# A change to a kernel

A Trainium2 kernel in raw Bass. Each change is traced through the code before it is run; then its result is given, and at the end why.

## The inputs

The reference program's inputs, by name, type and shape:

~~~text
x: float32 [12500, 64]
src: int32 [212500]
dst: int32 [212500]
edge_attr_16: float32 [212500, 16]
L0_gnn_enc_W: float32 [64, 64]
L0_gnn_enc_b: float32 [64]
L0_gnn_msg_W1: float32 [3, 144, 64]
L0_gnn_msg_b1: float32 [3, 64]
L0_gnn_msg_W2: float32 [3, 64, 64]
L0_gnn_msg_b2: float32 [3, 64]
L0_gnn_gru_Wih: float32 [3, 64, 192]
L0_gnn_gru_Whh: float32 [3, 64, 192]
L0_gnn_gru_bih: float32 [3, 192]
L0_gnn_gru_bhh: float32 [3, 192]
L0_gnn_ro_W1: float32 [64, 64]
L0_gnn_ro_b1: float32 [64]
L0_gnn_ro_W2: float32 [64, 64]
L0_gnn_ro_b2: float32 [64]
~~~

## The kernel

This version passes the check below. Parts that the changes do not touch are left out, as marked.

~~~python
import concourse.bass as bass
from concourse import mybir
from contextlib import ExitStack
F32 = mybir.dt.float32
BF16 = mybir.dt.bfloat16
I32 = mybir.dt.int32
U32 = mybir.dt.uint32
ALU = mybir.AluOpType
ACT = mybir.ActivationFunctionType
AX = mybir.AxisListType
LAYERS = 3
HID = 64
EDGE_DIM = 16
NODES = 12500
EDGES = 212500
EDGE_TILES = 8
STEP = EDGE_TILES * 128
STEPS = -(-EDGES // STEP)
WINDOW = 96
KEDGE = WINDOW + 1 + EDGE_DIM
GROUP = 4
GROUPS = STEPS // GROUP
BLOCKS = 2
RUN = EDGE_TILES // BLOCKS
PAIR = 2 * HID
HOT = WINDOW + 2
LOADS = 16 * (1 + GROUP)
LOOP_STEPS = 8
LOOPS = STEPS // LOOP_STEPS
CHUNK = 468
CPART = CHUNK // 4
CHUNKS = -(-NODES // CHUNK)
LOOPED = CHUNKS - 1
HALF = LOOP_STEPS // 2
NPAD = CHUNKS * CHUNK
NWIN = NPAD + WINDOW
MAX_PASSES = NODES // WINDOW + 1
LAST_NODES = NODES - (CHUNKS - 1) * CHUNK
LAST_PARTS = -(-LAST_NODES // 8) * 2
NLAST = (CHUNKS - 1) * CHUNK + LAST_PARTS * 4
GATHER_SLOTS = LOOP_STEPS
LAST_EDGES = EDGES - (STEPS - 1) * STEP
LAST_TILES = -(-LAST_EDGES // 128)
LAST_ROWS = LAST_EDGES - (LAST_TILES - 1) * 128
assert STEPS == GROUP * GROUPS and LAST_TILES == RUN + 1
SHORT = 16 * (EDGE_TILES - LAST_TILES)
CREDIT = GATHER_SLOTS
ROW_SLOTS = 4
PAIRS = CHUNKS // 2
X_PIECES = [(0, 1), (1, 4), (4, 9), (9, 14)]
ENC_PAIRS = PAIRS + 1
RANGES_AFTER = 10
WEIGHTS = 16
ONES = 6
assert CHUNKS == 2 * PAIRS + 1 and LOOPED == LOOPS
GRU_OPS = 6
NORM_OPS = 9
EPS = 1e-5
def build(nc, io):
    with ExitStack() as ctx:
        def sb(name, shape, dt=F32):
            return ctx.enter_context(nc.sbuf_tensor(name, shape, dt))
        def sem(name):
            return ctx.enter_context(nc.semaphore(name))
        p_tab = [nc.dram_tensor(f"p_tab{l}", [NPAD, HID], F32).ap() for l in range(LAYERS)]
        q_tab = [nc.dram_tensor(f"q_tab{l}", [NWIN, HID], F32).ap() for l in range(LAYERS)]
        rel_tab = nc.dram_tensor("rel_tab", [STEPS // 2, 2 * BLOCKS * 128], F32).ap()
        ident = sb("ident", [128, 128], BF16)
        zeros = sb("zeros", [128, CHUNK])
        iota_i = sb("iota_i", [128, HOT], I32)
        iota_f = sb("iota_f", [128, HOT])
# ... lines 72 to 91 left out
        bias_in = sb("bias_in", [HID, LAYERS])
# ... lines 93 to 100 left out
        masks = rel[:].rearrange("p s t -> p (s t)").bitcast(BF16).rearrange("p (b j g) -> p b j g", j=2, g=RUN)
# ... lines 102 to 116 left out
        state = sb("state", [128, NWIN])
# ... lines 118 to 124 left out
        hot_all = [sb(f"hot{s}", [128, GROUP * BLOCKS, HOT]) for s in range(2)]
# ... lines 126 to 135 left out
        both = pre_all[:].rearrange("p s g f -> p (s g f)")
# ... lines 137 to 146 left out
        zr = sb("zr", [128, CHUNK])
        n_hi = sb("n_hi", [128, CHUNK])
        zdiff = sb("zdiff", [128, CHUNK])
# ... lines 150 to 152 left out
        rn, npre, diff = n_hi[0:HID, :], zdiff[0:HID, :], h_next[0:HID, :]
# ... lines 154 to 157 left out
        x_rows = sb("x_rows", [CPART, 4, HID])
        y = sb("y", [CPART, 4, HID])
        yc = sb("yc", [CPART, 4, HID])
        ysq = sb("ysq", [CPART, 4, HID])
        ysum = sb("ysum", [CPART, 4])
        ymean = sb("ymean", [CPART, 4])
# ... lines 164 to 168 left out
        bank = [ctx.enter_context(nc.psum_tensor(f"bank{i}", [128, 512], F32)) for i in range(5)]
        iota_ps = bank[0][:, 0:WINDOW]
        sum_ps = bank[1]
        zr_ps, n_ps, pq_ps = bank[2], bank[3], bank[4]
        hott_ps = ctx.enter_context(nc.psum_tensor("hott_ps", [128, STEP], BF16))
        pre_ps = [ctx.enter_context(nc.psum_tensor(f"pre_ps{s}", [128, EDGE_TILES, HID], F32)) for s in range(2)]
        edge_ps = [pre_ps[s].rearrange("p g f -> p (g f)") for s in range(2)]
        low_ps, high_ps = (edge_ps[s][:, 0:STEPS] for s in range(2))
        apart_ps = hott_ps[:].bitcast(F32)[:, 0:1]
        node_ps = [bank[0][:, 0:BLOCKS * PAIR], hott_ps[:].bitcast(F32)[:, 0:BLOCKS * PAIR]]
        fold_ps = sum_ps[:, 0:WINDOW]
        count_ps = sum_ps[0:33, 128:128 + WINDOW + 1]
        consts = sem("consts")
        dst_in = sem("dst_in")
        steps_in = sem("steps_in")
        weights_in = sem("weights_in")
        extremes = sem("extremes")
        reduced = sem("reduced")
        ranges_ps = sem("ranges_ps")
        setup = sem("setup")
        vw_ps = sem("vw_ps")
# ... lines 190 to 207 left out
        hot_t_made = sem("hot_t_made")
        mixed = sem("mixed")
        with_edge = sem("with_edge")
        joined = sem("joined")
        masked = sem("masked")
        folded = sem("folded")
        spread_out = sem("spread_out")
        kept = sem("kept")
        counted = sem("counted")
        enc_in = sem("enc_in")
        x_in = [sem(f"x_in{q}") for q in range(len(X_PIECES))]
        w1_ps = sem("w1_ps")
        w1_sb = sem("w1_sb")
        enc_projected = sem("enc_projected")
        enc_staged = sem("enc_staged")
        stored = [sem(f"stored{s}") for s in range(2)]
        idx_in = [sem(f"idx_in{h}") for h in range(2)]
        edge_in = [sem(f"edge_in{s}") for s in range(2)]
        pace = sem("pace")
# ... lines 227 to 245 left out
        gru = sem("gru")
        n_ready = sem("n_ready")
# ... lines 248 to 254 left out
        norm = sem("norm")
        sd_ready = sem("sd_ready")
        out_done = sem("out_done")
        def done(k):
            return k + (CREDIT + 1)
        def slot_free(k, slots=2):
            return k + (CREDIT + 1 - slots)
        def single_free(k):
            return k + CREDIT
        def arrivals(k, s, each, slots=2):
            return (k - s) * (each // slots) + each
        def cols(c):
            return bass.ds(c * CHUNK, CHUNK)
        def before(l, c):
            return c + l * CHUNKS
        def stored_before(l, c):
            return 32 * (c + CHUNKS * l + ENC_PAIRS // 2)
        def all_stored(eng, l):
            eng.wait_ge(stored[0], 32 * (CHUNKS * l + ENC_PAIRS // 2))
            if l == 0:
                eng.wait_ge(stored[1], 32 * (ENC_PAIRS // 2))
        def enc_rows(table, i):
            rows = table.rearrange("(c p j) f -> p c (j f)", p=CPART, j=4)
            return rows[:, i::ENC_PAIRS]
        def settle(eng):
            eng.sem_inc(pace, 1)
        def load_flags(eng):
            eng.wait_ge(windows, 1)
            return (eng.value_load(flags[0:1, 0:1], min_val=1, max_val=MAX_PASSES),
                    eng.value_load(flags[0:1, 1:2], min_val=0, max_val=STEPS + MAX_PASSES))
        def run_slow(eng, l, passes, lead=None, front=None, back=None, trail=None, chunk_begin=None,
# ... lines 286 to 288 left out
            def part(what, i, k, g, j):
                if what:
                    n = i * LOOP_STEPS + j
                    what(l, n, k + n, (g[0] + n, g[1]), j % GATHER_SLOTS)
            def round_of_steps(i, k, g, first=False, final=False):
                for j in range(LOOP_STEPS):
                    if j + 2 < LOOP_STEPS or not final:
                        part(lead, i, k, g, j + 2)
                    if j + 1 < LOOP_STEPS or not final:
                        part(front, i, k, g, j + 1)
                    if j or not first:
                        part(trail, i, k, g, j - 1)
                    part(back, i, k, g, j)
# ... lines 302 to 323 left out
        def chunk_stages(m):
            i, j = m // LOOP_STEPS, m % LOOP_STEPS
            if i == 0:
                return []
            if i < LOOPS - 1:
                return [(i - 1, j)]
            return [(i - 1 + j // HALF, 2 * (j % HALF)), (i - 1 + j // HALF, 2 * (j % HALF) + 1)]
        def last_of(l, c):
            return l * STEPS + (8 * c + 7 if c < LOOPS - 1 else STEPS - HALF - 1 if c == LOOPS - 1 else STEPS - 1)
        def group_bases(eng, kind, g):
            return nc.values_load_multi_w_load_instructions(
                base_i[0:1, GROUP * g:GROUP * (g + 1)], engines=(kind,), min_val=0, max_val=NODES,
                skip_runtime_bounds_check_because="base_i is a destination, at most NODES")[1]
        def parts(c):
            return LAST_PARTS if isinstance(c, int) and c == CHUNKS - 1 else CPART
        def chunk_rows(table, c, n=CPART):
            rows = table.rearrange("(c p j) f -> c p j f", p=CPART, j=4)
            return rows[bass.ds(c, 1), 0:n].rearrange("o p j f -> (o p) j f")
        enc_ps_of = [(sum_ps, zr_ps), (n_ps, pq_ps)]
        def pq_view(ps, n=CPART):
            return ps[0:n, :].rearrange("p (j t f) -> p j t f", j=4, t=2)
# ... lines 345 to 370 left out
            def lead(l, m, k, g, s):
                if s % HALF == 0:
                    h = s // HALF
                    sp.wait_ge(added, done(k) - (HALF + 1))
                    settle(sp)
                    sp.dma_start(idx[h][:], io["src"][:, bass.ds(m, HALF), :]).then_inc(idx_in[h], 16)
            def front(l, m, k, g, s):
                s = s % 2
                if isinstance(m, int) and m == 0:
                    all_stored(sp, l)
                sp.wait_ge(combined, slot_free(k))
                settle(sp)
                sp.dma_start(pick[s][WINDOW + 1:KEDGE, :].rearrange("f (t p) -> f t p", p=128),
                             io["edge_k"][bass.ds(m, 1)].rearrange("o (t f) p -> f (o t) p", f=EDGE_DIM)).then_inc(edge_in[s], 16)
                base = sp.value_load(base_i[0:1, bass.ds(m, 1)], min_val=0, max_val=NODES)
                sp.dma_start(source[0:WINDOW, l, s, :], q_tab[l][bass.ds(base, WINDOW), :]).then_inc(edge_in[s], 16)
            def end_pass(l, w, k):
                sp.sem_inc(pass_read, 1)
                sp.wait_ge(windows, (passes + 1) * l + w + 2)
                settle(sp)
            def end_passes(l):
                sp.wait_ge(windows, (passes + 1) * (l + 1) + 1)
                settle(sp)
            def chunk_begin(l, c):
                pass
            def chunk_stage(l, j, c, last):
                if l == LAYERS - 1 and j == 2:
                    sp.wait_ge(norm, c * NORM_OPS + 1)
                    settle(sp)
                    sp.dma_start(x_rows[0:parts(c)], chunk_rows(io["x_pad"], c, parts(c))).then_inc(xr_in, 16)
# ... lines 401 to 403 left out
            def group_inputs(n, g):
                if n >= 2:
                    sp.wait_ge(mixed, GROUP * (n - 1))
                sp.dma_start(attrs[n % 2], io["edge_k"][GROUP * g:GROUP * (g + 1)].rearrange("s q p -> q s p")).then_inc(edges_in[n % 2], 16)
                wide = GROUP * BLOCKS * 128
                row = rel_tab.rearrange("p e -> (p e)")[wide * g:wide * (g + 1)]
                sp.dma_start(hot_rows[n % 2][0:WINDOW, :], row.unsqueeze(0).to_broadcast([WINDOW, wide])).then_inc(rows_in[n % 2], 16)
            def group_windows(l, n, g):
                bases = group_bases(sp, mybir.EngineType.SP, g)
                for j in range(GROUP):
                    here = q_tab[l][bass.ds(bases[j], WINDOW), :]
                    pairs = bass.AP(here.tensor, here.offset, [[HID, WINDOW], [1, PAIR]])
                    sp.dma_start(windows_sb[0:WINDOW, GROUP * (n % 2) + j, :], pairs).then_inc(edges_in[n % 2], 16)
            def fast_rows(c):
                if c:
                    sp.wait_ge(norm, (c - 1) * NORM_OPS + 1)
                sp.dma_start(x_rows[0:parts(c)], chunk_rows(io["x_pad"], c, parts(c))).then_inc(xr_in, 16)
# ... lines 421 to 476 left out
            def lead(l, m, k, g, s):
                h = s // HALF
                if s % HALF == 0:
                    pool.wait_ge(idx_in[h], arrivals(k, s, 16, LOOP_STEPS))
                pool.wait_ge(added, slot_free(k, GATHER_SLOTS))
                settle(pool)
                short = isinstance(m, int) and m == STEPS - 1
                for t in range(LAST_TILES if short else EDGE_TILES):
                    rows = LAST_ROWS if short and t == LAST_TILES - 1 else 128
                    pool.indirect_dma_start(
                        out=p_src[s][0:rows, t, :], out_offset=None, in_=p_tab[l][0:NODES, :],
                        in_offset=bass.IndirectOffsetOnAxis(ap=idx[h][0:rows, s % HALF, t:t + 1], axis=0)).then_inc(gathered[s], 16)
            def end_pass(l, w, k):
                pool.wait_ge(added, done(k))
                settle(pool)
                each = 16 * EDGE_TILES * STEPS // GATHER_SLOTS
                pool.inc_swdge_sem(gathered, [each] * (GATHER_SLOTS - 1) + [each - SHORT], mode="sub")
                pool.sem_inc(pass_read, 1)
# ... lines 495 to 552 left out
            def lead(l, m, k, g, s):
                s = s % 2
                pe.wait_ge(hot_t_ready, done(k))
                pe.wait_ge(pick_ready, single_free(k))
                for g in range(EDGE_TILES):
                    last = nc.tensor.transpose(hott_ps[0:WINDOW, g * 128:(g + 1) * 128], hot_t[s][:, g, :], ident[:])
                last.then_inc(flipped, 1)
            def front(l, m, k, g, s):
                s = s % 2
                pe.wait_ge(pick_ready, done(k))
                pe.wait_ge(edge_in[s], arrivals(k, s, 32))
                pe.wait_ge(added, slot_free(k))
                for g in range(EDGE_TILES):
                    last = nc.tensor.matmul(pre_ps[s][:, g, :], pick[s][0:KEDGE, g * 128:(g + 1) * 128],
                                            source[0:KEDGE, l, s, :], start=True, stop=True)
                last.then_inc(combined, 1)
            def back(l, m, k, g, s):
                s = s % 2
                pe.wait_ge(hot_ready, done(k))
                pe.wait_ge(msg_ready, done(k))
                pe.wait_ge(summed, single_free(k))
                for g in range(EDGE_TILES):
                    last = nc.tensor.matmul(sum_ps[0:HID + 1, 0:WINDOW], msg[s][:, g, :], hot[s][:, g, :],
                                            start=(g == 0), stop=(g == EDGE_TILES - 1))
                last.then_inc(scattered, 1)
            def chunk_begin(l, c):
                n, w = before(l, c), 4 * parts(c)
                pe.wait_ge(chunk_h_in, n + 1)
                if l == LAYERS - 1:
                    pe.wait_ge(hid_ready, c + 1)
                if l == 0:
                    settle(pe)
                    nc.tensor.matmul(n_ps[HID:128, 0:w], enc_w[HID:128, :], chunk[HID:128, 0:w],
                                     start=True, stop=True).then_inc(enc_ps, 1)
                    pe.wait_ge(enc_h, c + 1)
                for ps, g in ((zr_ps, 0), (n_ps, 2 * HID)):
                    nc.tensor.matmul(ps[:, 0:w], gate_w[HID:128, l, g:g + 128], chunk[HID:128, 0:w], start=True, stop=False)
# ... lines 590 to 630 left out
            def spread_step(k):
                l, n, s = k // STEPS, k // GROUP, k % GROUP
                pe.wait_ge(folded, k + 1)
                if l == 0:
                    parts_of = [(b, j) for b in range(BLOCKS) for j in range(2)]
                    for b, j in parts_of:
                        nc.tensor.matmul(count_ps, counts[n % 2][:, (s * BLOCKS + b) * 2 + j, :], hot_ones[n % 2][:, s * BLOCKS + b, 1 - j:HOT - j],
                                         start=(b + j == 0), stop=(b + j == 2))
                for b in range(BLOCKS):
                    last = nc.tensor.matmul(fold_ps, folds[:, b, :], hot_all[n % 2][:, s * BLOCKS + b, 1:WINDOW + 1],
                                            start=(b == 0), stop=(b == BLOCKS - 1))
                last.then_inc(spread_out, 1)
            def fast_chunk(l, c, j):
                n, w, here = before(l, c), 4 * parts(c), slice(c * CHUNK, c * CHUNK + 4 * parts(c))
                if j == 0:
                    if l == 0:
                        nc.tensor.matmul(n_ps[HID:128, 0:w], enc_w[HID:128, :], state[HID:128, here], start=True, stop=True).then_inc(enc_ps, 1)
                        pe.wait_ge(enc_h, c + 1)
                    pe.wait_ge(chunk_in, n + 1)
                    for ps, g in ((zr_ps, 0), (n_ps, 2 * HID)):
                        nc.tensor.matmul(ps[:, 0:w], gate_w[:, l, g:g + 128], state[:, here], start=True, stop=False)
                        end = nc.tensor.matmul(ps[:, 0:w], sum_w[:, l, g:g + 128], chunk_sum[:, 0:w], start=False, stop=True)
                    end.then_inc(gates_ps, 1)
                if j == 3:
                    pe.wait_ge(gru, GRU_OPS * (n + 1))
                    if l < LAYERS - 1:
                        hn = state[:, here].rearrange("q (p j) -> q j p", j=4)
                        for q in range(4):
                            end = nc.tensor.matmul(pq_ps[0:parts(c), q * PAIR:(q + 1) * PAIR], hn[HID:128, q, :],
                                                   w1_nodes[HID:128, l + 1, :], start=True, stop=True)
                        end.then_inc(projected, 1)
                    else:
                        nc.tensor.matmul(zr_ps[0:HID, 0:w], ro_w1[HID:128, :], state[HID:128, here],
                                         start=True, stop=True).then_inc(hid_ps, 1)
                if j == 4 and l == LAYERS - 1:
                    pe.wait_ge(hid_ready, c + 1)
                    hv = hid[:, 0:w].rearrange("q (p j) -> q j p", j=4)
                    for q in range(4):
                        end = nc.tensor.matmul(pq_ps[0:parts(c), q * HID:(q + 1) * HID], hv[:, q, :], ro_w2b[:],
                                               start=True, stop=True)
                    end.then_inc(y_ps, 1)
# ... lines 672 to 698 left out
        def _(act):
# ... lines 700 to 705 left out
            for i in range(ENC_PAIRS):
# ... lines 707 to 712 left out
                last.then_inc(enc_staged, 1)
            act.dma_start(state[HID:128, 0:NPAD], io["x_t"]).then_inc(state_in, 16)
            act.wait_ge(setup, 1)
            for l in range(LAYERS):
                act.wait_ge(vw_ps, l + 1)
                nc.scalar.copy(sum_w[:, l, 0:3 * HID], zr_ps[:, 0:3 * HID])
                nc.scalar.copy(gate_w[WINDOW - HID:HID, l, 0:3 * HID], n_ps[WINDOW - HID:HID, 0:3 * HID])
                nc.scalar.copy(count_w[HID:HID + 1, l, :], n_ps[HID:HID + 1, 0:3 * HID]).then_inc(vw_sb, 1)
            passes, slow = load_flags(act)
            act.wait_ge(cleared, ONES)
            act.wait_ge(bias_ready, 1)
            act.wait_ge(state_in, 16)
            def lead(l, m, k, g, s):
                s = s % 2
                act.wait_ge(flipped, done(k))
                act.wait_ge(combined, slot_free(k))
                nc.scalar.copy(pick[s][0:WINDOW, :], hott_ps[0:WINDOW, :]).then_inc(pick_ready, 1)
            def back(l, m, k, g, s):
                s = s % 2
                act.wait_ge(added, done(k))
                act.wait_ge(scattered, slot_free(k))
                nc.scalar.activation(msg[s][:, :, 0:HID], pre[s][:], ACT.Relu).then_inc(msg_ready, 1)
            def chunk_begin(l, c):
                n, w = before(l, c), 4 * parts(c)
                act.wait_ge(gru, n * GRU_OPS + 1)
                if l:
                    act.wait_ge(h_kept, CHUNKS * l + 1)
                settle(act)
                nc.scalar.copy(chunk[HID:128, 0:w], state[HID:128, bass.ds(c * CHUNK, w)]).then_inc(chunk_h_in, 1)
            def chunk_stage(l, j, c, last):
                n, w = before(l, c), 4 * parts(c)
                if j == 0:
                    act.wait_ge(summed, done(last))
                    settle(act)
                    nc.scalar.copy(chunk_sum[0:HID + 1, 0:w], sums[0:HID + 1, bass.ds(c * CHUNK, w)]).then_inc(chunk_in, 1)
                if j == 1:
                    act.wait_ge(gates_ps, n + 1)
                    nc.scalar.activation(zr[:, 0:w], zr_ps[:, 0:w], ACT.Sigmoid, bias=bias_zr[:, l:l + 1]).then_inc(zr_ready, 1)
                if j == 2:
                    act.wait_ge(gru, GRU_OPS * n + 4)
                    nc.scalar.activation(n_hi[HID:128, 0:w], npre[:, 0:w], ACT.Tanh, bias=bias_in[:, l:l + 1]).then_inc(n_ready, 1)
                if j == 3 and l < LAYERS - 1:
                    act.wait_ge(gru, GRU_OPS * (n + 1) + 1)
                    settle(act)
                    nc.scalar.copy(state[HID:128, bass.ds(c * CHUNK, w)], h_next[HID:128, 0:w]).then_inc(h_kept, 1)
                if j == 4 and l < LAYERS - 1:
                    act.wait_ge(projected, n + 2)
                    act.wait_ge(stored[0], stored_before(l, c))
                    nc.scalar.copy(stage[0:parts(c)].rearrange("p t j f -> p j t f"), pq_view(pq_ps, parts(c))).then_inc(staged, 1)
                    act.wait_ge(staged, n + 2)
                    act.dma_start(chunk_rows(p_tab[l + 1], c, parts(c)), stage[0:parts(c), 0]).then_inc(stored[0], 16)
                    act.dma_start(chunk_rows(q_tab[l + 1][0:NPAD, :], c, parts(c)), stage[0:parts(c), 1]).then_inc(stored[0], 16)
                if j == 4 and l == LAYERS - 1:
                    act.wait_ge(hid_ps, c + 2)
                    act.wait_ge(norm, c * NORM_OPS + 1)
                    nc.scalar.activation(hid[0:HID, 0:w], zr_ps[0:HID, 0:w], ACT.Relu, bias=ro_b1[:]).then_inc(hid_ready, 1)
                if j == 6 and l == LAYERS - 1:
                    act.wait_ge(norm, c * NORM_OPS + 8)
# ... lines 771 to 780 left out
            def fast_chunk(l, c, j):
                n, w, at = before(l, c), 4 * parts(c), c * CHUNK
                if j == 0:
                    act.wait_ge(kept, last_of(l, c) + 1)
                    nc.scalar.copy(chunk_sum[0:HID, 0:w], sums[0:HID, at + 1:at + 1 + w])
                    nc.scalar.copy(chunk_sum[HID:128, 0:w], sums[HID:128, at:at + w]).then_inc(chunk_in, 1)
                if j == 1:
                    act.wait_ge(gates_ps, n + 1)
                    nc.scalar.activation(zr[:, 0:w], zr_ps[:, 0:w], ACT.Sigmoid, bias=bias_zr[:, l:l + 1]).then_inc(zr_ready, 1)
                if j == 2:
                    act.wait_ge(gru, GRU_OPS * n + 3)
                    nc.scalar.activation(n_hi[HID:128, 0:w], npre[:, 0:w], ACT.Tanh, bias=bias_in[:, l:l + 1]).then_inc(n_ready, 1)
                if j == 4 and l < LAYERS - 1:
                    act.wait_ge(projected, n + 1)
                    act.wait_ge(stored[0], stored_before(l, c))
                    nc.scalar.copy(stage[0:parts(c)].rearrange("p t j f -> p j t f"), pq_view(pq_ps, parts(c))).then_inc(staged, 1)
                    act.wait_ge(staged, n + 1)
                    act.dma_start(chunk_rows(p_tab[l + 1], c, parts(c)), stage[0:parts(c), 0]).then_inc(stored[0], 16)
                    act.dma_start(chunk_rows(q_tab[l + 1][0:NPAD, :], c, parts(c)), stage[0:parts(c), 1]).then_inc(stored[0], 16)
                if j == 4 and l == LAYERS - 1:
                    act.wait_ge(hid_ps, c + 1)
                    nc.scalar.activation(hid[0:HID, 0:w], zr_ps[0:HID, 0:w], ACT.Relu, bias=ro_b1[:]).then_inc(hid_ready, 1)
                if j == 6 and l == LAYERS - 1:
                    act.wait_ge(norm, c * NORM_OPS + 7)
                    nc.scalar.activation(sd[0:parts(c)], veps[0:parts(c)], ACT.Sqrt).then_inc(sd_ready, 1)
                if j == 7 and l == LAYERS - 1:
                    act.wait_ge(norm, (c + 1) * NORM_OPS)
                    if c == CHUNKS - 1:
                        whole = LAST_NODES // 64 * 16
                        rows = io["out"][c * CHUNK:NODES, :].rearrange("(p j) f -> p j f", j=4)
                        act.dma_start(rows[0:whole], y_out[0:whole]).then_inc(out_done, 16)
                        act.dma_start(rows[whole:], y_out[whole:LAST_NODES // 4]).then_inc(out_done, 16)
                    else:
                        act.dma_start(chunk_rows(io["out"][0:(CHUNKS - 1) * CHUNK, :], c), y_out[:]).then_inc(out_done, 16)
            with act.If(slow == 0):
                act.wait_ge(enc_bias, 2)
                for l in range(LAYERS):
                    if l:
                        act.wait_ge(mixed, l * STEPS)
                    row = source[WINDOW:WINDOW + 1, l].rearrange("o t f -> o (t f)").unsqueeze(1)
                    nc.scalar.copy(windows_sb[WINDOW:WINDOW + 1], row.to_broadcast([1, 2 * GROUP, PAIR])).then_inc(bias_rows, 1)
                    for m in range(STEPS):
                        for c, j in chunk_stages(m):
                            fast_chunk(l, c, j)
                    for j in range(LOOP_STEPS):
                        fast_chunk(l, LOOPED, j)
                act.wait_ge(out_done, 16 * (CHUNKS + 1))
            with act.Else():
                for credit in (pick_ready, msg_ready):
                    act.sem_inc(credit, CREDIT)
                for credit in (staged, h_kept, hid_ready):
                    act.sem_inc(credit, 1)
                act.sem_inc(out_done, 16)
                act.wait_ge(vw_sb, LAYERS)
                nc.scalar.copy(sum_w[HID:HID + 1, :, 0:3 * HID], count_w[HID:HID + 1]).then_inc(vw_sb, 1)
                for l in range(LAYERS):
                    run_slow(act, l, passes, lead, None, back, None, chunk_begin, chunk_stage)
                act.wait_ge(out_done, 16 * (CHUNKS + 2))
        @block.vector
        def _(dve):
# ... lines 841 to 846 left out
            nc.vector.memset(units, 1.0)
            nc.vector.memset(sums[:, ENC_PAIRS * CHUNK:], 0.0).then_inc(sums_clear, 1)
            dve.wait_ge(consts, 2)
            dve.wait_ge(steps_in, 16)
            nc.vector.tensor_reduce(low_high[:, 0, :], dst_steps, AX.X, ALU.min)
            nc.vector.tensor_reduce(low_high[:, 1, :], dst_steps, AX.X, ALU.max).then_inc(extremes, 1)
            dve.wait_ge(extremes, 1)
            steps_on = ident[0:STEPS // 2, 0:STEPS // 2].unsqueeze(2).to_broadcast([STEPS // 2, STEPS // 2, 2])
# ... lines 855 to 860 left out
            nc.vector.tensor_tensor(masks[:, :, 1, :], runs, runs[:, :, 0:1].to_broadcast([128, STEPS * BLOCKS, RUN]),
                                    ALU.subtract).then_inc(prepared, 1)
            dve.wait_ge(first_in, 16)
            nc.vector.tensor_tensor(first_rel.rearrange("p (j e) -> p j e", j=2), first_i.rearrange("p (j e) -> p j e", j=2),
                                    low_high[:, 0, :].unsqueeze(2).to_broadcast([STEPS // 2, 2, BLOCKS * 128]), ALU.subtract).then_inc(first_done, 1)
            dve.wait_ge(prepared, 1)
            whole = masks[:, 0:STEPS * BLOCKS - 1, 1, :]
            nc.vector.tensor_reduce(far[:], whole, AX.XY, ALU.max)
            nc.vector.tensor_reduce(near[:], whole, AX.XY, ALU.min).then_inc(prepared, 1)
            dve.wait_ge(prepared, 2)
            nc.vector.tensor_scalar(apart[:], far[:], 1.0, None, ALU.is_gt)
# ... lines 872 to 875 left out
            def link(op):
                chain[0] += 1
                op.then_inc(setup, 1)
                dve.wait_ge(setup, chain[0])
# ... lines 880 to 913 left out
            def rel_of(m):
                return rel[:, bass.ds(m, 1), :].rearrange("p o g -> p (o g)").unsqueeze(2).to_broadcast([128, EDGE_TILES, WINDOW])
            node = iota_ps.unsqueeze(1).to_broadcast([128, EDGE_TILES, WINDOW])
            def lead(l, m, k, g, s):
                s = s % 2
                dve.wait_ge(flipped, slot_free(k))
                nc.vector.tensor_tensor(hot_t[s][:], rel_of(m), node, ALU.is_equal).then_inc(hot_t_ready, 1)
            def front(l, m, k, g, s):
                s = s % 2
                dve.wait_ge(scattered, slot_free(k))
                nc.vector.tensor_tensor(hot[s][:], rel_of(m), node, ALU.is_equal).then_inc(hot_ready, 1)
            def back(l, m, k, g, s):
                r, s = s, s % 2
                g, shorts = g
                if isinstance(m, int) and m == STEPS - 1:
                    shorts += 1
                landed = arrivals(g, r, 16 * EDGE_TILES, GATHER_SLOTS)
                dve.wait_ge(gathered[r], landed - SHORT * shorts if r == GATHER_SLOTS - 1 else landed)
                dve.wait_ge(combined, done(k))
                dve.wait_ge(msg_ready, slot_free(k))
                nc.vector.tensor_tensor(pre[s][:], pre_ps[s][:], p_src[r][:], ALU.add).then_inc(added, 1)
            def trail(l, m, k, g, s):
                base = dve.value_load(base_i[0:1, bass.ds(m, 1)], min_val=0, max_val=NODES)
                dve.wait_ge(scattered, done(k))
                dve.wait_ge(summed, single_free(k))
                here = bass.ds(base, WINDOW)
                nc.vector.tensor_tensor(sums[0:HID + 1, here], sum_ps[0:HID + 1, 0:WINDOW], sums[0:HID + 1, here],
                                        ALU.add).then_inc(summed, 1)
            def end_pass(l, w, k):
                dve.wait_ge(hot_ready, done(k))
                dve.wait_ge(pass_read, (passes * l + w + 1) * 2)
                nc.vector.tensor_scalar(rel[:], rel[:], float(-WINDOW), None, ALU.add)
                nc.vector.tensor_scalar(start_f[:], start_f[:], float(WINDOW), None, ALU.add).then_inc(window_step, 1)
                dve.wait_ge(window_step, (passes + 1) * l + w + 1)
                nc.vector.tensor_scalar(base_i[:], start_f[:], float(NODES), None, ALU.min).then_inc(windows, 1)
                dve.wait_ge(windows, (passes + 1) * l + w + 2)
                settle(dve)
            def end_passes(l):
                nc.vector.tensor_tensor(rel[:], dst_i[:], base_all[:].unsqueeze(2).to_broadcast([128, STEPS, EDGE_TILES]), ALU.subtract)
                nc.vector.tensor_copy(start_f[:], base_f).then_inc(window_step, 1)
                nc.vector.tensor_scalar(base_i[:], base_f, float(NODES), None, ALU.min).then_inc(windows, 1)
                dve.wait_ge(windows, (passes + 1) * (l + 1) + 1)
                settle(dve)
            def chunk_begin(l, c):
                w = 4 * parts(c)
                if l == 0:
                    dve.wait_ge(enc_ps, c + 1)
                    nc.vector.tensor_scalar(chunk[HID:128, 0:w], n_ps[HID:128, 0:w], enc_b[HID:128, :], None,
                                            ALU.add).then_inc(enc_h, 1)
            def chunk_stage(l, j, c, last):
                n, w = before(l, c), 4 * parts(c)
                g0 = GRU_OPS * n + 1
                if j == 1:
                    dve.wait_ge(chunk_in, n + 1)
                    dve.wait_ge(summed, done(last))
                    nc.vector.tensor_copy(sums[0:HID + 1, bass.ds(c * CHUNK, w)], zeros[0:HID + 1, 0:w]).then_inc(gru, 1)
                    dve.wait_ge(zr_ready, n + 1)
                    nc.vector.scalar_tensor_tensor(rn[:, 0:w], n_ps[HID:128, 0:w], bias_hn[HID:128, l:l + 1], zr[HID:128, 0:w],
                                                   ALU.add, ALU.mult).then_inc(gru, 1)
                    dve.wait_ge(gru, g0 + 2)
                    nc.vector.tensor_tensor(npre[:, 0:w], n_ps[0:HID, 0:w], rn[:, 0:w], ALU.add).then_inc(gru, 1)
                if j == 2:
                    dve.wait_ge(n_ready, n + 1)
                    nc.vector.tensor_tensor(diff[:, 0:w], chunk[HID:128, 0:w], n_hi[HID:128, 0:w], ALU.subtract).then_inc(gru, 1)
                    dve.wait_ge(gru, g0 + 4)
                    nc.vector.tensor_tensor(zdiff[HID:128, 0:w], zr[0:HID, 0:w], diff[:, 0:w], ALU.mult).then_inc(gru, 1)
                    dve.wait_ge(gru, g0 + 5)
                    if l < LAYERS - 1:
                        dve.wait_ge(projected, n + 1)
                        dve.wait_ge(h_kept, n + 1)
                    else:
                        dve.wait_ge(hid_ps, c + 1)
                    nc.vector.tensor_tensor(h_next[HID:128, 0:w], n_hi[HID:128, 0:w], zdiff[HID:128, 0:w], ALU.add).then_inc(gru, 1)
                if j == 5 and l == LAYERS - 1:
                    n0, p = c * NORM_OPS + 1, parts(c)
                    dve.wait_ge(y_ps, c + 1)
                    dve.wait_ge(xr_in, c * 16 + 16)
                    nc.vector.tensor_tensor(y[0:p], pq_ps[0:p, 0:4 * HID].rearrange("p (j f) -> p j f", j=4), x_rows[0:p], ALU.add).then_inc(norm, 1)
                    dve.wait_ge(norm, n0 + 1)
                    nc.vector.tensor_reduce(ysum[0:p], y[0:p], AX.X, ALU.add).then_inc(norm, 1)
                    dve.wait_ge(norm, n0 + 2)
                    nc.vector.tensor_scalar(ymean[0:p], ysum[0:p], 1.0 / HID, None, ALU.mult).then_inc(norm, 1)
                    dve.wait_ge(norm, n0 + 3)
                    nc.vector.tensor_tensor(yc[0:p], y[0:p], ymean[0:p].unsqueeze(2).to_broadcast([p, 4, HID]), ALU.subtract).then_inc(norm, 1)
                    dve.wait_ge(norm, n0 + 4)
                    nc.vector.tensor_tensor(ysq[0:p], yc[0:p], yc[0:p], ALU.mult).then_inc(norm, 1)
                    dve.wait_ge(norm, n0 + 5)
                    nc.vector.tensor_reduce(vsum[0:p], ysq[0:p], AX.X, ALU.add).then_inc(norm, 1)
                    dve.wait_ge(norm, n0 + 6)
                    nc.vector.tensor_scalar(veps[0:p], vsum[0:p], 1.0 / HID, EPS, ALU.mult, ALU.add).then_inc(norm, 1)
                if j == 6 and l == LAYERS - 1:
                    n0, p = c * NORM_OPS + 1, parts(c)
                    dve.wait_ge(sd_ready, c + 1)
                    nc.vector.reciprocal(rstd[0:p], sd[0:p]).then_inc(norm, 1)
                    dve.wait_ge(norm, n0 + 8)
                    dve.wait_ge(out_done, c * 16 + 16)
                    nc.vector.tensor_tensor(y_out[0:p], yc[0:p], rstd[0:p].unsqueeze(2).to_broadcast([p, 4, HID]), ALU.mult).then_inc(norm, 1)
            def make_hot(n):
                g = n % GROUPS
                first = rel_first[:, GROUP * g:GROUP * (g + 1), :].rearrange("p s b -> p (s b)").unsqueeze(2).to_broadcast([128, GROUP * BLOCKS, HOT])
                nc.vector.tensor_tensor(hot_all[n % 2][:], first, iota_f[:].unsqueeze(1).to_broadcast([128, GROUP * BLOCKS, HOT]), ALU.is_equal)
                if n < GROUPS:
                    runs = masks[:, GROUP * BLOCKS * g:GROUP * BLOCKS * (g + 1)].rearrange("p b j g -> p (b j) g")
                    nc.vector.tensor_reduce(run_counts[:], runs, AX.X, ALU.add).then_inc(counted, 1)
                    dve.wait_ge(counted, n + 1)
                    nc.vector.tensor_copy(counts[n % 2][:, :, 32], run_counts[:])
            def make_hot_t(n):
                rows = hot_rows[n % 2][0:WINDOW, :]
                dve.wait_ge(rows_in[n % 2], 16 * (n // 2 + 1))
                nc.vector.tensor_scalar(rows, rows, row_f[0:WINDOW, 0:1], None, ALU.is_equal).then_inc(hot_t_made, 1)
            def landed(k):
                m, l = k % STEPS, k // STEPS
                full = l * (STEPS // ROW_SLOTS) + m // ROW_SLOTS + 1
                short = l + (m == STEPS - 1) if m % ROW_SLOTS == (STEPS - 1) % ROW_SLOTS else 0
                return 16 * (EDGE_TILES * full - (EDGE_TILES - LAST_TILES) * short)
            def edge_sums(k):
                m, r = k % STEPS, k % ROW_SLOTS
                rows = p_src[r].rearrange("p t f -> p (t f)")
                dve.wait_ge(gathered[r], landed(k))
                dve.wait_ge(mixed, k + 1)
                nc.vector.tensor_tensor(rows, edge_ps[k % 2], rows, ALU.add).then_inc(with_edge, 1)
                five = [128, BLOCKS, 2, RUN, HID]
                dve.wait_ge(with_edge, k + 1)
                nc.vector.tensor_tensor(
                    both.rearrange("p (f b j g) -> p b j g f", b=BLOCKS, j=2, g=RUN),
                    rows.rearrange("p (b g f) -> p b g f", b=BLOCKS, g=RUN).unsqueeze(2).to_broadcast(five),
                    node_ps[k % 2].rearrange("p (b j f) -> p b j f", b=BLOCKS, j=2).unsqueeze(3).to_broadcast(five), ALU.add).then_inc(joined, 1)
                dve.wait_ge(joined, k + 1)
                runs = both.rearrange("p (f e) -> p f e", f=HID)
                edge_masks = masks[:, BLOCKS * m:BLOCKS * (m + 1)].rearrange("p b j g -> p (b j g)").unsqueeze(1).to_broadcast([128, HID, 2 * EDGE_TILES])
                nc.vector.scalar_tensor_tensor(runs, runs, 0.0, edge_masks, ALU.max, ALU.mult).then_inc(masked, 1)
            def fold(k):
                dve.wait_ge(masked, k + 1)
                nc.vector.tensor_reduce(folds[:].rearrange("p b (j f) -> p (b j) f", j=2), both.rearrange("p (f e g) -> p e f g", g=RUN, f=HID),
                                        AX.X, ALU.add).then_inc(folded, 1)
            def keep(k, base):
                dve.wait_ge(spread_out, k + 1)
                if k < STEPS:
                    here = bass.ds(base, WINDOW + 1)
                    nc.vector.tensor_tensor(state[32:33, here], count_ps[32:33, :], state[32:33, here], ALU.add)
                here = bass.ds(base + 1, WINDOW)
                nc.vector.tensor_tensor(sums[:, here], fold_ps, sums[:, here], ALU.add).then_inc(kept, 1)
            def fast_chunk(l, c, j):
                n, w, here = before(l, c), 4 * parts(c), slice(c * CHUNK, c * CHUNK + 4 * parts(c))
                g0 = GRU_OPS * n
                if j == 0 and l == 0:
                    dve.wait_ge(enc_ps, c + 1)
                    nc.vector.tensor_scalar(state[HID:128, here], n_ps[HID:128, 0:w], enc_b[HID:128, :], None,
                                            ALU.add).then_inc(enc_h, 1)
                if j == 1:
                    dve.wait_ge(chunk_in, n + 1)
                    nc.vector.memset(sums[:, c * CHUNK:c * CHUNK + (w if c < CHUNKS - 1 else w + 4)], 0.0).then_inc(gru, 1)
                    dve.wait_ge(zr_ready, n + 1)
                    nc.vector.scalar_tensor_tensor(rn[:, 0:w], n_ps[HID:128, 0:w], bias_hn[HID:128, l:l + 1], zr[HID:128, 0:w],
                                                   ALU.add, ALU.mult).then_inc(gru, 1)
                    dve.wait_ge(gru, g0 + 2)
                    nc.vector.tensor_tensor(npre[:, 0:w], n_ps[0:HID, 0:w], rn[:, 0:w], ALU.add).then_inc(gru, 1)
                if j == 2:
                    dve.wait_ge(n_ready, n + 1)
                    nc.vector.tensor_tensor(diff[:, 0:w], state[HID:128, here], n_hi[HID:128, 0:w], ALU.subtract).then_inc(gru, 1)
                    dve.wait_ge(gru, g0 + 4)
                    nc.vector.tensor_tensor(zdiff[HID:128, 0:w], zr[0:HID, 0:w], diff[:, 0:w], ALU.mult).then_inc(gru, 1)
                    dve.wait_ge(gru, g0 + 5)
                    nc.vector.tensor_tensor(state[HID:128, here], n_hi[HID:128, 0:w], zdiff[HID:128, 0:w], ALU.add).then_inc(gru, 1)
                if j == 5 and l == LAYERS - 1:
                    n0, p = c * NORM_OPS, parts(c)
                    dve.wait_ge(y_ps, c + 1)
                    dve.wait_ge(xr_in, c * 16 + 16)
                    nc.vector.tensor_tensor(y[0:p], pq_ps[0:p, 0:4 * HID].rearrange("p (j f) -> p j f", j=4), x_rows[0:p], ALU.add).then_inc(norm, 1)
                    dve.wait_ge(norm, n0 + 1)
                    nc.vector.tensor_reduce(ysum[0:p], y[0:p], AX.X, ALU.add).then_inc(norm, 1)
                    dve.wait_ge(norm, n0 + 2)
                    nc.vector.tensor_scalar(ymean[0:p], ysum[0:p], 1.0 / HID, None, ALU.mult).then_inc(norm, 1)
                    dve.wait_ge(norm, n0 + 3)
                    nc.vector.tensor_tensor(yc[0:p], y[0:p], ymean[0:p].unsqueeze(2).to_broadcast([p, 4, HID]), ALU.subtract).then_inc(norm, 1)
                    dve.wait_ge(norm, n0 + 4)
                    nc.vector.tensor_tensor(ysq[0:p], yc[0:p], yc[0:p], ALU.mult).then_inc(norm, 1)
                    dve.wait_ge(norm, n0 + 5)
                    nc.vector.tensor_reduce(vsum[0:p], ysq[0:p], AX.X, ALU.add).then_inc(norm, 1)
                    dve.wait_ge(norm, n0 + 6)
                    nc.vector.tensor_scalar(veps[0:p], vsum[0:p], 1.0 / HID, EPS, ALU.mult, ALU.add).then_inc(norm, 1)
                if j == 6 and l == LAYERS - 1:
                    n0, p = c * NORM_OPS, parts(c)
                    dve.wait_ge(sd_ready, c + 1)
                    nc.vector.reciprocal(rstd[0:p], sd[0:p]).then_inc(norm, 1)
                    dve.wait_ge(norm, n0 + 8)
                    if c:
                        dve.wait_ge(out_done, c * 16)
                    nc.vector.tensor_tensor(y_out[0:p], yc[0:p], rstd[0:p].unsqueeze(2).to_broadcast([p, 4, HID]), ALU.mult).then_inc(norm, 1)
            with dve.If(slow == 0):
                last_masks = masks[:, STEPS * BLOCKS - 1]
                dve.wait_ge(prepared, 4)
                nc.vector.memset(last_masks[:, 0, 1:], 0.0)
                nc.vector.memset(last_masks[:, 1, :], 0.0)
                nc.vector.memset(counts_all[:], 0.0)
                nc.vector.tensor_tensor(rel_first[:], dst_i[:].rearrange("p s (b g) -> p s b g", g=RUN)[:, :, :, 0],
                                        base_all[:].unsqueeze(2).to_broadcast([128, STEPS, BLOCKS]), ALU.subtract).then_inc(prepared, 1)
                dve.wait_ge(prepared, 5)
                make_hot(0)
                make_hot_t(0)
                dve.wait_ge(cleared, ONES)
                for l in range(LAYERS):
                    bases = None
                    for m in range(STEPS):
                        k = l * STEPS + m
                        edge_sums(k)
                        if m:
                            keep(k - 1, bases[(m - 1) % GROUP])
                        fold(k)
                        if m % GROUP == 0:
                            bases = group_bases(dve, mybir.EngineType.DVE, m // GROUP)
                        if m % GROUP == 1 and k // GROUP + 1 < LAYERS * GROUPS:
                            make_hot(k // GROUP + 1)
                        if m % GROUP == 2 and k // GROUP + 1 < LAYERS * GROUPS:
                            make_hot_t(k // GROUP + 1)
                        for c, j in chunk_stages(m):
                            fast_chunk(l, c, j)
                    keep(l * STEPS + STEPS - 1, bases[GROUP - 1])
                    for j in range(LOOP_STEPS):
                        fast_chunk(l, LOOPED, j)
            with dve.Else():
                for credit in (hot_t_ready, hot_ready, added, summed):
                    dve.sem_inc(credit, CREDIT)
                dve.sem_inc(gru, 1)
                dve.sem_inc(norm, 1)
                dve.wait_ge(prepared, 4)
                nc.vector.tensor_tensor(rel[:], dst_i[:], base_all[:].unsqueeze(2).to_broadcast([128, STEPS, EDGE_TILES]), ALU.subtract).then_inc(prepared, 1)
                dve.wait_ge(prepared, 5)
                for l in range(LAYERS):
                    if l:
                        dve.wait_ge(gru, GRU_OPS * CHUNKS * l + 1)
                    run_slow(dve, l, passes, lead, front, back, trail, chunk_begin, chunk_stage, end_pass, end_passes)
def kernel(**inputs):
# ... lines 1147 to 1151 left out
    def pad(v, n, fill=0):
        out = np.full((n,) + v.shape[1:], fill, v.dtype)
        out[:len(v)] = v
        return out
# ... lines 1156 to 1161 left out
    def gates(v):
        return v.reshape(v.shape[:-1] + (3, HID))[..., [1, 0, 2], :].reshape(v.shape)
# ... lines 1164 to 1198 left out
    for name, v in arrays.items():
# ... lines 1200 to 1203 left out
        io[name] = nc.dram_tensor(f"in_{name}", v.shape, dt, kind="ExternalInput").ap()
    io["out"] = nc.dram_tensor("out", (NODES, HID), F32, kind="ExternalOutput").ap()
# ... lines 1206 to 1209 left out
~~~

## The check

Each version is built for the chip and then run in the instruction-level simulator with its race detector on. The run must end, and the outputs must be finite and agree with the reference within bounds. A version can fail by a data race, a semaphore race, a deadlock, NaN or inf, wrong values, a read of memory that it has not written, or a refusal by the build. The simulator fills memory that was never written with NaN and refuses most reads of bytes that still belong to an earlier tile.

## Change 1, to the kernel above

~~~diff
--- before.py
+++ after.py
@@ -177,6 +177,8 @@
         apart_ps = hott_ps[:].bitcast(F32)[:, 0:1]
         node_ps = [bank[0][:, 0:BLOCKS * PAIR], hott_ps[:].bitcast(F32)[:, 0:BLOCKS * PAIR]]
         fold_ps = sum_ps[:, 0:WINDOW]
+        spots_ps = sum_ps[:, 256:256 + HOT]
+        masks_ps = sum_ps[:, 384:384 + GROUP * 2 * EDGE_TILES]
         count_ps = sum_ps[0:33, 128:128 + WINDOW + 1]
         consts = sem("consts")
         dst_in = sem("dst_in")
@@ -214,6 +216,8 @@
         spread_out = sem("spread_out")
         kept = sem("kept")
         counted = sem("counted")
+        in_psum = sem("in_psum")
+        masks_in = sem("masks_in")
         enc_in = sem("enc_in")
         x_in = [sem(f"x_in{q}") for q in range(len(X_PIECES))]
         w1_ps = sem("w1_ps")
@@ -789,7 +793,7 @@
                     nc.scalar.activation(zr[:, 0:w], zr_ps[:, 0:w], ACT.Sigmoid, bias=bias_zr[:, l:l + 1]).then_inc(zr_ready, 1)
                 if j == 2:
                     act.wait_ge(gru, GRU_OPS * n + 3)
-                    nc.scalar.activation(n_hi[HID:128, 0:w], npre[:, 0:w], ACT.Tanh, bias=bias_in[:, l:l + 1]).then_inc(n_ready, 1)
+                    nc.scalar.activation(n_ps[HID:128, 0:w], npre[:, 0:w], ACT.Tanh, bias=bias_in[:, l:l + 1]).then_inc(n_ready, 1)
                 if j == 4 and l < LAYERS - 1:
                     act.wait_ge(projected, n + 1)
                     act.wait_ge(stored[0], stored_before(l, c))
@@ -1011,7 +1015,7 @@
             def make_hot(n):
                 g = n % GROUPS
                 first = rel_first[:, GROUP * g:GROUP * (g + 1), :].rearrange("p s b -> p (s b)").unsqueeze(2).to_broadcast([128, GROUP * BLOCKS, HOT])
-                nc.vector.tensor_tensor(hot_all[n % 2][:], first, iota_f[:].unsqueeze(1).to_broadcast([128, GROUP * BLOCKS, HOT]), ALU.is_equal)
+                nc.vector.tensor_tensor(hot_all[n % 2][:], first, spots_ps.unsqueeze(1).to_broadcast([128, GROUP * BLOCKS, HOT]), ALU.is_equal)
                 if n < GROUPS:
                     runs = masks[:, GROUP * BLOCKS * g:GROUP * BLOCKS * (g + 1)].rearrange("p b j g -> p (b j) g")
                     nc.vector.tensor_reduce(run_counts[:], runs, AX.X, ALU.add).then_inc(counted, 1)
@@ -1038,9 +1042,15 @@
                     both.rearrange("p (f b j g) -> p b j g f", b=BLOCKS, j=2, g=RUN),
                     rows.rearrange("p (b g f) -> p b g f", b=BLOCKS, g=RUN).unsqueeze(2).to_broadcast(five),
                     node_ps[k % 2].rearrange("p (b j f) -> p b j f", b=BLOCKS, j=2).unsqueeze(3).to_broadcast(five), ALU.add).then_inc(joined, 1)
+            def drop_masked(k):
+                m = k % STEPS
                 dve.wait_ge(joined, k + 1)
+                if k % GROUP == 0:
+                    group_masks = masks[:, BLOCKS * m:BLOCKS * (m + GROUP)].rearrange("p b j g -> p (b j g)")
+                    nc.vector.tensor_copy(masks_ps, group_masks).then_inc(masks_in, 1)
+                    dve.wait_ge(masks_in, k // GROUP + 1)
                 runs = both.rearrange("p (f e) -> p f e", f=HID)
-                edge_masks = masks[:, BLOCKS * m:BLOCKS * (m + 1)].rearrange("p b j g -> p (b j g)").unsqueeze(1).to_broadcast([128, HID, 2 * EDGE_TILES])
+                edge_masks = masks_ps[:, k % GROUP * 2 * EDGE_TILES:(k % GROUP + 1) * 2 * EDGE_TILES].unsqueeze(1).to_broadcast([128, HID, 2 * EDGE_TILES])
                 nc.vector.scalar_tensor_tensor(runs, runs, 0.0, edge_masks, ALU.max, ALU.mult).then_inc(masked, 1)
             def fold(k):
                 dve.wait_ge(masked, k + 1)
@@ -1070,22 +1080,23 @@
                     nc.vector.tensor_tensor(npre[:, 0:w], n_ps[0:HID, 0:w], rn[:, 0:w], ALU.add).then_inc(gru, 1)
                 if j == 2:
                     dve.wait_ge(n_ready, n + 1)
-                    nc.vector.tensor_tensor(diff[:, 0:w], state[HID:128, here], n_hi[HID:128, 0:w], ALU.subtract).then_inc(gru, 1)
+                    nc.vector.tensor_tensor(n_ps[0:HID, 0:w], state[HID:128, here], n_ps[HID:128, 0:w], ALU.subtract).then_inc(gru, 1)
                     dve.wait_ge(gru, g0 + 4)
-                    nc.vector.tensor_tensor(zdiff[HID:128, 0:w], zr[0:HID, 0:w], diff[:, 0:w], ALU.mult).then_inc(gru, 1)
+                    nc.vector.tensor_tensor(zdiff[HID:128, 0:w], zr[0:HID, 0:w], n_ps[0:HID, 0:w], ALU.mult).then_inc(gru, 1)
                     dve.wait_ge(gru, g0 + 5)
-                    nc.vector.tensor_tensor(state[HID:128, here], n_hi[HID:128, 0:w], zdiff[HID:128, 0:w], ALU.add).then_inc(gru, 1)
+                    nc.vector.tensor_tensor(state[HID:128, here], n_ps[HID:128, 0:w], zdiff[HID:128, 0:w], ALU.add).then_inc(gru, 1)
                 if j == 5 and l == LAYERS - 1:
                     n0, p = c * NORM_OPS, parts(c)
                     dve.wait_ge(y_ps, c + 1)
                     dve.wait_ge(xr_in, c * 16 + 16)
-                    nc.vector.tensor_tensor(y[0:p], pq_ps[0:p, 0:4 * HID].rearrange("p (j f) -> p j f", j=4), x_rows[0:p], ALU.add).then_inc(norm, 1)
+                    ys = pq_ps[0:p, 0:4 * HID].rearrange("p (j f) -> p j f", j=4)
+                    nc.vector.tensor_tensor(ys, ys, x_rows[0:p], ALU.add).then_inc(norm, 1)
                     dve.wait_ge(norm, n0 + 1)
-                    nc.vector.tensor_reduce(ysum[0:p], y[0:p], AX.X, ALU.add).then_inc(norm, 1)
+                    nc.vector.tensor_reduce(ysum[0:p], ys, AX.X, ALU.add).then_inc(norm, 1)
                     dve.wait_ge(norm, n0 + 2)
                     nc.vector.tensor_scalar(ymean[0:p], ysum[0:p], 1.0 / HID, None, ALU.mult).then_inc(norm, 1)
                     dve.wait_ge(norm, n0 + 3)
-                    nc.vector.tensor_tensor(yc[0:p], y[0:p], ymean[0:p].unsqueeze(2).to_broadcast([p, 4, HID]), ALU.subtract).then_inc(norm, 1)
+                    nc.vector.tensor_tensor(yc[0:p], ys, ymean[0:p].unsqueeze(2).to_broadcast([p, 4, HID]), ALU.subtract).then_inc(norm, 1)
                     dve.wait_ge(norm, n0 + 4)
                     nc.vector.tensor_tensor(ysq[0:p], yc[0:p], yc[0:p], ALU.mult).then_inc(norm, 1)
                     dve.wait_ge(norm, n0 + 5)
@@ -1102,6 +1113,8 @@
                     nc.vector.tensor_tensor(y_out[0:p], yc[0:p], rstd[0:p].unsqueeze(2).to_broadcast([p, 4, HID]), ALU.mult).then_inc(norm, 1)
             with dve.If(slow == 0):
                 last_masks = masks[:, STEPS * BLOCKS - 1]
+                dve.wait_ge(enc_staged, ENC_PAIRS)
+                nc.vector.tensor_copy(spots_ps, iota_i[:]).then_inc(in_psum, 1)
                 dve.wait_ge(prepared, 4)
                 nc.vector.memset(last_masks[:, 0, 1:], 0.0)
                 nc.vector.memset(last_masks[:, 1, :], 0.0)
@@ -1109,6 +1122,7 @@
                 nc.vector.tensor_tensor(rel_first[:], dst_i[:].rearrange("p s (b g) -> p s b g", g=RUN)[:, :, :, 0],
                                         base_all[:].unsqueeze(2).to_broadcast([128, STEPS, BLOCKS]), ALU.subtract).then_inc(prepared, 1)
                 dve.wait_ge(prepared, 5)
+                dve.wait_ge(in_psum, 1)
                 make_hot(0)
                 make_hot_t(0)
                 dve.wait_ge(cleared, ONES)
@@ -1119,13 +1133,14 @@
                         edge_sums(k)
                         if m:
                             keep(k - 1, bases[(m - 1) % GROUP])
-                        fold(k)
-                        if m % GROUP == 0:
-                            bases = group_bases(dve, mybir.EngineType.DVE, m // GROUP)
+                        drop_masked(k)
                         if m % GROUP == 1 and k // GROUP + 1 < LAYERS * GROUPS:
                             make_hot(k // GROUP + 1)
                         if m % GROUP == 2 and k // GROUP + 1 < LAYERS * GROUPS:
                             make_hot_t(k // GROUP + 1)
+                        fold(k)
+                        if m % GROUP == 0:
+                            bases = group_bases(dve, mybir.EngineType.DVE, m // GROUP)
                         for c, j in chunk_stages(m):
                             fast_chunk(l, c, j)
                     keep(l * STEPS + STEPS - 1, bases[GROUP - 1])
~~~

### Trace

1. Hunks in order.
 - PSUM views: `spots_ps` is bank 1 columns 256:354 (HOT = 98), and `masks_ps` is bank 1 columns 384:448 (4·2·8 = 64).
 - Semaphores: `in_psum` and `masks_in`.
 - ACT `fast_chunk` j = 2: Tanh writes `n_ps[64:128]` (bank 3) in place of `n_hi[64:128]`.
 - `make_hot`: reads `spots_ps` in place of `iota_f`.
 - `edge_sums` is split. The new `drop_masked(k)` copies four steps of masks to PSUM and multiplies from there.
 - DVE `fast_chunk` j = 2: the difference goes to `n_ps[0:64]`, and tanh is read from `n_ps[64:128]`.
 - DVE j = 5: `y` is replaced by an in-place sum in `pq_ps` (bank 4).
 - Branch start: a wait on `enc_staged`, a copy of `iota_i` to `spots_ps`, and a wait on `in_psum`.
 - Main loop: order is now `edge_sums`, `keep(k-1)`, `drop_masked`, `make_hot`/`make_hot_t`, `fold`, `group_bases`, chunk stages.

2. Bank 1 layout. `fold_ps` has columns 0:96, `count_ps` 128:225, spots 256:354, masks 384:448, with 512 available. The column ranges are disjoint. Both new views are fp32, so the Trainium skill's rule of 4-byte writes by VectorE into PSUM holds for both copies.

3. Do the `start=True` matmuls of `spread_step` destroy spots or masks? The Trainium skill's PSUM page says `first_mm` clears bits over the bank, not data, and unwritten bytes keep their values. No matmul accumulates onto columns 256:448. The data survives.

4. Can PE write bank 1 while DVE reads spots or masks there? PE's `spread_step(k)` waits `folded >= k + 1`. Its end is `spread_out` = k+1, which `keep(k)` waits for. So PE is in bank 1 only between the end of `fold(k)` and the wait in `keep(k)`.
 Between those, DVE runs `group_bases` (SBUF), chunk stages (banks 3 and 4), and `edge_sums(k+1)` (banks `edge_ps`, `node_ps`). None is bank 1. `drop_masked(k+1)` and `make_hot` follow `keep(k)` and precede `fold(k+1)`.
 Trip k = 0: no keep, `drop_masked(0)` copies the masks, `fold(0)` raises `folded` to 1. Trip k = 1: `edge_sums(1)`, `keep(0)` waits `spread_out` 1, `drop_masked(1)`, `make_hot(1)`, `fold(1)`. Trip k = 207: afterwards `keep(207)` waits 208. Trip k = 208 has m = 0 and no keep, but `keep(207)` has already drained PE before `drop_masked(208)`. The old position of `make_hot`, after `fold(k)`, would have collided; the move is what prevents it.

5. Is `make_hot` complete when PE is released by `fold`? The PSUM page calls the VectorE queue strict FIFO, and the VectorE page says the next operation does not start until the pipe empties, though that drain is not a visibility fence. PE's later use is at another group: `make_hot(1)` at k = 1 is first used by `spread_step(4)`, after `folded` 5, several waited DVE instructions later. For the bank, `make_hot` only reads PSUM and `fold` follows it, so its reads end before `fold` signals.

6. Do the moved builders overwrite something live? `make_hot(n)` at k = 4(n-1)+1 rewrites `hot_all[n % 2]`, last read in group n-2 by step 4(n-1)-1 = k-2. `keep(k-2)` ran one trip earlier. `make_hot_t(n)` waits `rows_in`, whose DMA needs `mixed >= 4(n-1)`; `edge_sums(k)` at k = 4n-2 has already waited `mixed` 4n-1. It does not need `folded(k)`, so no printed cycle appears.

7. `masked` is now later than `keep(k-1)`. `keep(k-1)` waits on `spread_step(k-1)`, which waits on `folded` k, already given by `fold(k-1)`. The step does not need `masked(k)`. The mixing code on PE is left out in part; what it may wait for is not guessed.

8. `masks_ps` traffic. At k = 0, `masks_in` becomes 1 and the wait is for 1; at k = 4 the wait is for 2; at k = 620 it is for 156 = 3·52. The last reader of the previous group is the multiply at k-1, and `fold(k-1)` waits `masked >= k`, so the overwrite is ordered. Indices: source `BLOCKS*m : BLOCKS*(m+4)` gives 8·2·4 = 64 values; slice `(k % 4)*16` selects b, j, g of step m, the same sixteen as before. At m = 204 the source ends at 416 = STEPS·BLOCKS. The memsets of `last_masks` and `prepared` 5 precede. The multiply has only `edge_masks` in PSUM, so the one-PSUM-input limit holds.

9. `spots_ps` at the start. Bank 1 is also used by the encoder through `enc_ps_of`. ACT increments `enc_staged` once per pair, 14 pairs, and DVE waits for 14; then the staging reads of the bank are over and PE has finished writing it. ACT's encoder loop stands before its `setup` wait and before the flags, so no printed line makes it need this branch. RAW: `in_psum` 1 is waited before `make_hot(0)`. The source `iota_i` is int32, [128, 98], converted to fp32 exactly at such sizes. Whether `iota_f` is the plain conversion of `iota_i` is set in lines left out; the shapes and names agree. DVE's `dve.wait_ge(consts, 2)` precedes, but what it covers is left out.

10. Bank 3, chunk n. ACT's Tanh waits `gru >= 6n + 3`, the `npre` operation, which was DVE's last read of `n_ps`. DVE next touches bank 3 only after `n_ready >= n + 1`. Operation 4 reads SBUF `state[64:128]` and PSUM `n_ps[64:128]` and writes `n_ps[0:64]`: one PSUM input. Operation 5 waits g0+4 and takes `n_ps[0:64]`; operation 6 waits g0+5. The count stays six.
 When does PE write bank 3 again? At the next chunk's j = 0. `chunk_stages` keeps chunks sequential, including m = 200 to 207, where chunks 24 and 25 take two stages per trip, and `LOOPED` = 26 afterwards. PE's j = 3 has waited `gru >= 6(n+1)`, which is operation 6, the last bank 3 reader. The extended lifetime is covered, also across layers and for the l = 0 encoder matmul.

11. Bank 4 in the last layer. `ys` is now live until the `yc` operation, norm n0+4. PE overwrites it at j = 4 of chunk c+1, after `hid_ready` c+2. That needs PE's j = 3 matmul, which needs `gru` of chunk c+1. DVE issues those operations after its j = 5 of chunk c, where `ysq` waits `norm >= n0 + 4`. So the reads are over. The in-place add has one PSUM input `ys` and SBUF `x_rows`; each later use waits the add (n0+1) first. For c = 26, p = 84, within what the matmul wrote. `x_rows` is still released by the first norm increment, its only reader.

12. The slow branch still uses `n_hi`, `diff` and `y` by their old lines, and writes no new view. PSUM totals five banks plus `hott_ps` and two `pre_ps`, eight as before, as the new names are views.

13. Weighing. No fault follows from the printed lines. The riskiest access is DVE's reading of `masks_ps` and `spots_ps` in the bank PE writes folds to; `dve.wait_ge(spread_out, k + 1)` in `keep`, together with both reads standing before `fold`, closes it. The residue is the hidden meaning of `iota_i` and hidden waits on `masked`. The forecast is a pass.

Verdict before the run: it passes the check (chance of passing: 85 in 100).

### Result

The version passed the check. It also gave the right result on a Trainium2 chip.

## Why change 1 passed

A near version failed with a data race:

~~~text
PsumBankConflict: PSUM bank conflict (core 0): DVE READ(bank1) and the earlier Activation WRITE(bank1) both use PSUM bank 1, partitions 0-31, and nothing orders them: the earlier instruction is Activation instruction #42 and engine DVE is only synchronized with Activation instructions through #40.
Prior Instruction I-34200 : ACT TensorCopy out=[dt.float32@bank1_set+448:[[512, 128], [1, 64]]] in=[dt.bfloat16@rel_set+64:[[3328, 128], [1, 64]]]  update:S[masks_in]++1
[cut]
~~~

From that version to this one (the hunks that bear on the fault; 2 others are left out):

~~~diff
--- before.py
+++ after.py
@@ -818,14 +817,6 @@
                     else:
                         act.dma_start(chunk_rows(io["out"][0:(CHUNKS - 1) * CHUNK, :], c), y_out[:]).then_inc(out_done, 16)
-            def masks_of(n):
-                g = n % GROUPS
-                if n >= 2:
-                    act.wait_ge(masked, GROUP * (n - 1))
-                nc.scalar.copy(masks_ps[n % 2], masks[:, GROUP * BLOCKS * g:GROUP * BLOCKS * (g + 1)].rearrange("p b j g -> p (b j g)")).then_inc(masks_in, 1)
             with act.If(slow == 0):
                 act.wait_ge(enc_bias, 2)
-                act.wait_ge(masks_made, 1)
-                for n in range(2):
-                    masks_of(n)
                 for l in range(LAYERS):
                     if l:
@@ -834,6 +825,4 @@
                     nc.scalar.copy(windows_sb[WINDOW:WINDOW + 1], row.to_broadcast([1, 2 * GROUP, PAIR])).then_inc(bias_rows, 1)
                     for m in range(STEPS):
-                        if m % GROUP == 0 and 2 <= l * GROUPS + m // GROUP + 1 < LAYERS * GROUPS:
-                            masks_of(l * GROUPS + m // GROUP + 1)
                         for c, j in chunk_stages(m):
                             fast_chunk(l, c, j)
@@ -1054,9 +1043,13 @@
                     rows.rearrange("p (b g f) -> p b g f", b=BLOCKS, g=RUN).unsqueeze(2).to_broadcast(five),
                     node_ps[k % 2].rearrange("p (b j f) -> p b j f", b=BLOCKS, j=2).unsqueeze(3).to_broadcast(five), ALU.add).then_inc(joined, 1)
+            def drop_masked(k):
+                m = k % STEPS
                 dve.wait_ge(joined, k + 1)
                 if k % GROUP == 0:
+                    group_masks = masks[:, BLOCKS * m:BLOCKS * (m + GROUP)].rearrange("p b j g -> p (b j g)")
+                    nc.vector.tensor_copy(masks_ps, group_masks).then_inc(masks_in, 1)
                     dve.wait_ge(masks_in, k // GROUP + 1)
                 runs = both.rearrange("p (f e) -> p f e", f=HID)
-                edge_masks = masks_ps[k // GROUP % 2][:, k % GROUP * 2 * EDGE_TILES:(k % GROUP + 1) * 2 * EDGE_TILES].unsqueeze(1).to_broadcast([128, HID, 2 * EDGE_TILES])
+                edge_masks = masks_ps[:, k % GROUP * 2 * EDGE_TILES:(k % GROUP + 1) * 2 * EDGE_TILES].unsqueeze(1).to_broadcast([128, HID, 2 * EDGE_TILES])
                 nc.vector.scalar_tensor_tensor(runs, runs, 0.0, edge_masks, ALU.max, ALU.mult).then_inc(masked, 1)
             def fold(k):
@@ -1125,5 +1118,5 @@
                 dve.wait_ge(prepared, 4)
                 nc.vector.memset(last_masks[:, 0, 1:], 0.0)
-                nc.vector.memset(last_masks[:, 1, :], 0.0).then_inc(masks_made, 1)
+                nc.vector.memset(last_masks[:, 1, :], 0.0)
                 nc.vector.memset(counts_all[:], 0.0)
                 nc.vector.tensor_tensor(rel_first[:], dst_i[:].rearrange("p s (b g) -> p s b g", g=RUN)[:, :, :, 0],
@@ -1141,11 +1134,12 @@
                         if m:
                             keep(k - 1, bases[(m - 1) % GROUP])
-                        fold(k)
-                        if m % GROUP == 0:
-                            bases = group_bases(dve, mybir.EngineType.DVE, m // GROUP)
+                        drop_masked(k)
                         if m % GROUP == 1 and k // GROUP + 1 < LAYERS * GROUPS:
                             make_hot(k // GROUP + 1)
                         if m % GROUP == 2 and k // GROUP + 1 < LAYERS * GROUPS:
                             make_hot_t(k // GROUP + 1)
+                        fold(k)
+                        if m % GROUP == 0:
+                            bases = group_bases(dve, mybir.EngineType.DVE, m // GROUP)
                         for c, j in chunk_stages(m):
                             fast_chunk(l, c, j)
~~~

Bank 1 is where this could most easily have broken: PE folds and counts into it, and VectorE now also reads `spots_ps` and reads and writes `masks_ps` there. Separate columns do not help: the Trainium skill's PSUM page says that two engines must not use one bank and quadrant at once.

The passing code keeps them apart. `keep(k-1)` waits `spread_out`, so PE has finished step k-1. `drop_masked(k)` and `make_hot` come next, and only then does `fold(k)` raise `folded`, which releases PE. At the start, `dve.wait_ge(enc_staged, ENC_PAIRS)` orders the spots copy after the encoder's staging.

The near version let ACT fill the masks. `masks_of(0)` and `masks_of(1)` ran back to back after `masks_made`, with nothing holding them against VectorE's bank 1 reads. The message names the write: column 448, source offset 64, and only ACT's instruction #42, so n = 1. The VectorE read is cut. It is likely `make_hot(0)` on `spots_ps`, before any `masks_in` wait. Here VectorE's own `tensor_copy(masks_ps, ...)` does the filling, so no ACT access remains in the main loop.

By its code the near version would also have put PE against VectorE, with `make_hot` after `fold(k)`. Its multiply before `keep(k-1)` may have done the same, which depends on the left-out order of PE's mixing and spreading (neither was reached by the run).

The trace in hindsight. Step 4 decided it: both new readers stand after the `spread_out` wait and before `fold`, and it rightly says that `make_hot` after `fold(k)` would have collided; the near version has that order. Step 8 gives the filling copy to VectorE, which removes the ACT write that the near version's message blames, though the trace never treats ACT as a rival for the bank in the loop.

Recounted: 14 encoder pairs, 208 steps, `masks_in` 156 at k = 620, 84 partitions in the last chunk.

Steps 7 and 9 rested partly on left-out lines: the mixing code's waits, what `consts` covers and how `iota_f` is made. The passing runs in the simulator and on the chip settle these doubts for the input tested.

To carry over. When constants move into a PSUM bank that another engine uses, list every engine's access to that bank and quadrant, whatever the columns, and check that each lies in a window closed by a completion wait at both ends. Include the engine that fills the constants, since a wait for its first fill does not cover its second.
